# A change to a kernel

A Trainium2 kernel in raw Bass. Each change is traced through the code before it is run; then its result is given, and at the end why.

## The inputs

From the reference program:

~~~python
kernel_name = 'mk_conv_seq_d2_conv_nchw64_b81aa8'
~~~

The reference program's inputs, by name, type and shape:

~~~text
x: float32 [16, 64, 192, 192]
L0_conv_Ws: float32 [9, 64]
L0_conv_bs: float32 [9]
L0_conv_W1: float32 [12, 64]
L0_conv_b1: float32 [12]
L0_conv_W2: float32 [576, 12]
L0_conv_b2: float32 [576]
L0_conv_std_ch: float32 [576]
L0_conv_Wc: float32 [64, 64, 3, 3]
L0_conv_bc: float32 [64]
L1_conv_sw1: float32 [9, 64]
L1_conv_sb1: float32 [9]
L1_conv_sstd1: float32 [9]
L1_conv_cw1_1: float32 [12, 64]
L1_conv_cb1_1: float32 [12]
L1_conv_cw2_1: float32 [576, 12]
L1_conv_cb2_1: float32 [576]
L1_conv_cstd1: float32 [576]
L1_conv_sw2: float32 [9, 64]
L1_conv_sb2: float32 [9]
L1_conv_sstd2: float32 [9]
L1_conv_cw1_2: float32 [12, 64]
L1_conv_cb1_2: float32 [12]
L1_conv_cw2_2: float32 [576, 12]
L1_conv_cb2_2: float32 [576]
L1_conv_cstd2: float32 [576]
~~~

## The kernel

This version passes the check below. Parts that the changes do not touch are left out, as marked.

~~~python
from contextlib import ExitStack
import numpy as np
import concourse.bass as bass
from concourse import mybir
F32 = mybir.dt.float32
BF16 = mybir.dt.bfloat16
ALU = mybir.AluOpType
ACT = mybir.ActivationFunctionType
AX_X = mybir.AxisListType.X
ds = bass.ds
IMAGES, C, H, W = 16, 64, 192, 192
TAPS, MID = 9, 12
P = 128
HALVES = 2
HROWS = H // HALVES
PITCH = W + 1
IMG = (HROWS + 2) * PITCH + 2
ROWS = 4
TILE = ROWS * W
TILES = HROWS // ROWS
CHUNK = TILE // 2
PPITCH = 256
PARTS = 3
# ... lines 24 to 45 stand in the diff
    with ctx:
        def sb(name, shape, dt=F32):
            return ctx.enter_context(nc.sbuf_tensor(name, shape, dt))
        def pb(name, shape):
            return ctx.enter_context(nc.psum_tensor(name, shape, F32))
        def sem(name):
            return ctx.enter_context(nc.semaphore(name))
# ... lines 53 to 60 stand in the diff
        high = sb("high", [P, CHUNK], BF16)
        rest = squares
        middle = sb("middle", [P, CHUNK], BF16)
        filters = sb("filters", [P, 2, CHUNK], BF16)
# ... lines 65 to 76 stand in the diff
        wmean = sb("wmean", [P, DDFS])
        bspatial = sb("bspatial", [1, DDFS, TAPS])
        bmean = sb("bmean", [1, DDFS])
# ... lines 80 to 85 stand in the diff
        cf_mean = sb("cf_mean", [P, 1])
        cf_sq = sb("cf_sq", [P, TAPS])
        cf_var = sb("cf_var", [P, 1])
        cf_std = sb("cf_std", [P, 1])
        cf_inv = sb("cf_inv", [P, 1])
        cf = sb("cf", [P, TAPS])
        spread = [pb(f"spread{i}", [P, ROWS * PPITCH]) for i in range(2)]
# ... lines 93 to 106 stand in the diff
        squares_ready = sem("squares_ready")
        var_ready = sem("var_ready")
        inv_step = sem("inv_step")
        normed_ready = sem("normed_ready")
        high_ready = sem("high_ready")
        rest_ready = sem("rest_ready")
        middle_ready = sem("middle_ready")
        split_ready = sem("split_ready")
        spread_ready = sem("spread_ready")
        product_ready = sem("product_ready")
        sum_step = sem("sum_step")
        acc_ready = sem("acc_ready")
# ... lines 119 to 124 stand in the diff
        hidden_ready = sem("hidden_ready")
        cf_psum = sem("cf_psum")
        cf_step = sem("cf_step")
        cf_std_step = sem("cf_std_step")
        stored = [sem(f"stored{i}") for i in range(2)]
        def added(im, ddf, i=0):
            return im * (TILES * sum(ADDS)) + (TILES * sum(ADDS[:ddf]) + PRIMED) + i * ADDS[ddf]
        def rows(img, r, count, dv):
            return img[:, ds(r * PITCH + dv, count * PITCH)].rearrange("p (r w) -> p r w", w=PITCH)[:, :, 0:W]
        def psum_rows(t, r=0, count=ROWS):
# ... lines 135 to 144 stand in the diff
            step(TILES - 1, TILES // 2 - 1, 1, last=True)
        source = (img_a, img_a, img_b)
# ... lines 147 to 195 stand in the diff
            for par in range(2):
                sp.wait_ge(stored[par], IMAGES * TILES // 2 * HALVES * 16 + PRIMED)
        @block.gpsimd
        def _(pool):
            nc.gpsimd.memset(img_a[:, :], 0.0).then_inc(zeroed, 1)
# ... lines 201 to 222 left out
        def _(act):
            nc.scalar.preload_act_table_set("natural_log_exp_and_others")
            act.wait_ge(weights_ready, 1)
            def invert(m, ddf):
# ... lines 227 to 235 left out
                nc.scalar.activation(rstd[:], rstd[:], ACT.Ln, bias=masks[:, 2:3]).then_inc(inv_step, 1)
                act.wait_ge(inv_step, 4 * m + 3)
                nc.scalar.activation(rstd[:], rstd[:], ACT.Exp, scale=-1.0).then_inc(inv_step, 1)
            def round_parts(m):
                act.wait_ge(normed_ready, m + 1 + PRIMED)
# ... lines 241 to 264 stand in the diff
                        act.wait_ge(acc_ready, im * (2 * TILES) + (ddf - 1) * TILES + i + 1)
                        if ddf == 1:
                            nc.scalar.activation(rows(img_b, i * ROWS + 1, ROWS, 1), psum_rows(acc), ACT.Relu,
                                                 accum_out=sums[:, ds(i, 1)]).then_inc(tile_done, 1)
                        else:
                            nc.scalar.activation(flat(result[:, par, :]), psum_rows(acc),
                                                 ACT.Copy).then_inc(tile_done, 1)
# ... lines 272 to 284 stand in the diff
            nc.vector.memset(wfilt[:], 0.0).then_inc(prep, 1)
            nc.vector.memset(brow, 1.0).then_inc(prep, 1)
            dve.wait_ge(consts_in, 12 * 16)
            nc.vector.tensor_reduce(wmean[:], wspatial[:], AX_X, ALU.add).then_inc(prep, 1)
            nc.vector.tensor_reduce(bmean[:], bspatial[:], AX_X, ALU.add).then_inc(prep, 1)
# ... lines 290 to 316 left out
            def normalise(m, ddf):
                dve.wait_ge(inv_step, 4 * m + 4)
                nc.vector.scalar_tensor_tensor(out=normed[:], in0=p_filt[:, 0:CHUNK], scalar=bcol[:, ddf:ddf + 1],
                                               in1=rstd[:], op0=ALU.add, op1=ALU.mult).then_inc(normed_ready, 1)
            def take_high(m):
                dve.wait_ge(high_ready, m + 1)
                nc.vector.scalar_tensor_tensor(out=rest[:], in0=high[:], scalar=masks[:, 0:1], in1=normed[:],
                                               op0=ALU.mult, op1=ALU.add).then_inc(rest_ready, 1)
            def take_middle(m, par):
# ... lines 326 to 387 stand in the diff
                        for tap in range(TAPS):
                            if tap == 0:
                                dst = prod[:, par, :]
# ... lines 391 to 394 left out
                            else:
                                dst = prod[:, SLOTS[ddf > 0][tap], :]
                            if ddf == 0 and 1 <= tap <= 7 and not first:
                                dve.wait_ge(sum_step, added(im, ddf, i - 1) + tap)
                            if ddf and tap in (1, 3, 4) and not first:
# ... lines 400 to 405 stand in the diff
                                scalar=cf[:, tap:tap + 1], in1=psum_rows(spread[(par + tap) % 2]),
                                op0=ALU.mult, op1=ALU.mult).then_inc(product_ready, 1)
                            if ddf == 0 and not first:
                                if tap == 1:
# ... lines 410 to 435 stand in the diff
            for d in range(DDFS):
                mm = nc.tensor.matmul(p_filt[:, d:d + 1], lhsT=brow[:, d, :], rhs=ident[0:1, 0:1], start=True, stop=True)
            mm.then_inc(bias_psum, 1)
            pe.wait_ge(weights_ready, 1)
            def filt(m, i, ddf):
                pe.wait_ge(normed_ready, m + PRIMED)
                for chunk in range(2):
                    mm = nc.tensor.matmul(flat(p_filt[:, 0:CHUNK]), lhsT=wfilt[:, ddf, chunk, :],
                                          rhs=rows(source[ddf], i * ROWS + 2 * chunk + 1, 2, 1),
                                          start=(chunk == 0), stop=(chunk == 1))
                mm.then_inc(filt_ready, 1)
            def variance(m):
                pe.wait_ge(squares_ready, m + 1)
                nc.tensor.matmul(p_var[:, 0:CHUNK], lhsT=wvar[:], rhs=squares[:], start=True,
                                 stop=True).then_inc(var_ready, 1)
            def add(slot, chunk, start=False, stop=False):
# ... lines 452 to 474 stand in the diff
                            pe.wait_ge(tile_done, base + i + PRIMED)
                            add(slot2, 0, start=True)
# ... lines 477 to 483 left out
                        if tap == 6:
                            add(SLOTS[1][8], 1)
                        if tap == 7:
                            pe.wait_ge(sum_step, added(im, ddf, i) + ADDS[ddf])
# ... lines 488 to 546 stand in the diff
           L1_conv_cw1_2, L1_conv_cb1_2, L1_conv_cw2_2, L1_conv_cb2_2, L1_conv_cstd2):
# ... lines 548 to 550 left out
    a = np.asarray
    wspatial = np.zeros((P, DDFS, TAPS), f32)
# ... lines 553 to 559 stand in the diff
            (L0_conv_Ws, L0_conv_bs, L0_conv_W1, L0_conv_b1, L0_conv_W2, L0_conv_b2, L0_conv_std_ch),
            (L1_conv_sw1, L1_conv_sb1, L1_conv_cw1_1, L1_conv_cb1_1, L1_conv_cw2_1, L1_conv_cb2_1, L1_conv_cstd1),
# ... lines 562 to 588 stand in the diff
    for chunk in range(2):
        for part in range(PARTS):
            masks[chunk * 64 + part * 18:chunk * 64 + part * 18 + 18, 0] = -1.0 if part > 0 else 0.0
            masks[chunk * 64 + part * 18:chunk * 64 + part * 18 + 18, 1] = -1.0 if part > 1 else 0.0
            for half in range(HALVES):
# ... lines 594 to 601 stand in the diff
    nc = bacc.Bacc("TRN2", target_bir_lowering=False, num_devices=1)
# ... lines 603 to 608 left out
~~~

## The check

Each version is built for the chip and then run in the instruction-level simulator with its race detector on. The run must end, and the outputs must be finite and agree with the reference within bounds. A version can fail by a data race, a semaphore race, a deadlock, NaN or inf, wrong values, a read of memory that it has not written, or a refusal by the build. The simulator fills memory that was never written with NaN and refuses most reads of bytes that still belong to an earlier tile. The race detector takes semaphore waits and drains, with what follows from them, as order. Queue order serves between TensorE's matmuls and transposes, except in the row-tile case below; on another engine it does not order a compute instruction's write after an earlier compute instruction's read, whatever the distance. It also counts as data races, when nothing orders them, two engines on one PSUM bank and 32-partition quadrant, reads included; two matmuls from different row tiles of one tiling mode into one bank and quadrant; and two Pool instructions in which different Q7 cores both read or both write the same 16 partitions, the cores being counted from each operand's start partition. A wait on an engine's compute instruction covers its earlier compute instructions. Most reads of SBUF or PSUM bytes last written under another tensor's name are refused, padding included.

## Change 1, to the kernel above

~~~diff
--- before.py
+++ after.py
@@ -24,22 +24,25 @@
 FILTERS = PARTS * HALVES * TAPS
 DDFS = 3
 PER_IMAGE = DDFS * TILES
-PIECE_ENDS = (24, 48, 72, 88, 96)
-PIECES = len(PIECE_ENDS)
-PIECE_STARTS = (0,) + PIECE_ENDS[:-1]
+PIECE = 2 * ROWS
+PIECES = HROWS // PIECE
 SLOPE = 0.1
 EPS = 1e-10
 TINY = 2.0 ** -63
 STD_SPATIAL = 1.4142135623730951 / 3
 CF_STEPS = 9
-PRIMED = 1
+PRIMED = 2
 RESIDUAL = "residual"
 ADDED = ((1, 2, 3, 4, 5, 6, 7), (1, 3, 4, 6, 7), (RESIDUAL, 1, 3, 4, 6, 7))
 SLOTS = ({1: 2, 2: 3, 3: 4, 4: 5, 5: 6, 6: 7, 7: 8}, {1: 2, 3: 3, 4: 4, 6: 2, 7: 3, 5: 7, 8: 8})
 TAP2_SLOTS = (5, 6)
 ADDS = tuple(len(a) for a in ADDED)
-CONV_SUMS = HROWS // 2 + 1
-CONV_GROUPS = HROWS // 2
+PAIRS = H // 2
+HPAIRS = PAIRS // 2
+BLOCKS = 6
+CONV_GROUPS = TILES
+CONV_SUMS = CONV_GROUPS + 1
+HOME = CONV_SUMS * 2 * 16
 def ddf_stack_kernel(nc, x, wspatial_in, bspatial_in, w1_in, b1_in, w2_in, tabs_in, wconv_in, bconv_in,
                      ident_in, wvar_in, wcopy_in, masks_in, out):
     ctx = ExitStack()
@@ -53,8 +56,10 @@
         img_a = sb("img_a", [P, IMG])
         img_b = sb("img_b", [P, IMG])
         prod = sb("prod", [P, 9, TILE])
-        wcopy_f32 = prod[:, 0:3, :].rearrange("p a n -> p (a n)")
+        wcopy_f32 = prod[:, 0:2, :].rearrange("p a n -> p (a n)")[:, 0:TAPS * P]
         result = sb("result", [P, 2, TILE])
+        conv_pairs = sb("conv_pairs", [P, HALVES, CHUNK])
+        conv_rows = sb("conv_rows", [P, TILE])
         squares = sb("squares", [P, CHUNK])
         rstd = sb("rstd", [P, CHUNK])
         normed = sb("normed", [P, CHUNK])
@@ -65,12 +70,12 @@
         wfilt = sb("wfilt", [P, DDFS, 2, P])
         wvar = sb("wvar", [P, P])
         ident = sb("ident", [P, P])
-        wcopy = sb("wcopy", [P, 2 * TAPS, P], BF16)
-        wconv = sb("wconv", [P, TAPS, P])
+        wcopy = sb("wcopy", [P, TAPS, P], BF16)
+        wconv = sb("wconv", [P, BLOCKS, P])
         bconv = sb("bconv", [P, 1])
         w1 = sb("w1", [P, DDFS, 32])
         b1 = sb("b1", [32 * DDFS, 1])
-        w2 = sb("w2", [32 * DDFS, TAPS, P])
+        w2 = sb("w2", [32 * DDFS, TAPS, C])
         tabs = sb("tabs", [P, 3, DDFS, TAPS])
         masks = sb("masks", [P, 4])
         wspatial = sb("wspatial", [P, DDFS, TAPS])
@@ -80,6 +85,7 @@
         brow = prod[0:1, 8, 0:DDFS * P].rearrange("p (d m) -> p d m", d=DDFS)
         bcol = sb("bcol", [P, DDFS])
         sums = sb("sums", [P, CONV_SUMS])
+        x_sums = sb("x_sums", [P, PIECES])
         pooled = sb("pooled", [P, 1])
         hidden = sb("hidden", [32 * DDFS, 1])
         cf_raw = sb("cf_raw", [P, TAPS])
@@ -93,14 +99,18 @@
         acc = pb("acc", [P, ROWS * PPITCH])
         p_filt = pb("p_filt", [P, 512])
         p_var = pb("p_var", [P, 512])
+        p_cf = p_filt[:, CHUNK:CHUNK + TAPS]
+        p_hidden = p_var[:, CHUNK:CHUNK + 1]
         consts_in = sem("consts_in")
         zeroed = sem("zeroed")
         prep = sem("prep")
         bias_rows = sem("bias_rows")
         bias_psum = sem("bias_psum")
         weights_ready = sem("weights_ready")
-        x_in = [sem(f"x_in{i}") for i in range(PIECES)]
+        x_in = sem("x_in")
         x_summed = sem("x_summed")
+        edge_zeroed = sem("edge_zeroed")
+        paired = [sem(f"paired{i}") for i in range(2)]
         halo_a = sem("halo_a")
         halo_b = sem("halo_b")
         filt_ready = sem("filt_ready")
@@ -119,6 +129,8 @@
         total_ready = sem("total_ready")
         tile_done = sem("tile_done")
         conv_ready = sem("conv_ready")
+        conv_staged = sem("conv_staged")
+        conv_home = [sem(f"conv_home{i}") for i in range(2)]
         conv_stored = sem("conv_stored")
         pooled_ready = sem("pooled_ready")
         hidden_psum = sem("hidden_psum")
@@ -135,10 +147,15 @@
             return t[:, r * PPITCH:(r + count) * PPITCH].rearrange("p (r w) -> p r w", w=PPITCH)[:, :, 0:W]
         def flat(t):
             return t.rearrange("p (r w) -> p r w", w=W)
-        def tiles(eng, step):
+        def started(i, first):
+            return not isinstance(i, int) or i >= first
+        def tiles(eng, step, peeled=2):
             step(0, 0, 0, edge=True)
             step(1, 0, 1, edge=True)
-            with eng.Fori(1, TILES // 2 - 1) as pair:
+            if peeled == 4:
+                step(2, 1, 0)
+                step(3, 1, 1)
+            with eng.Fori(peeled // 2, TILES // 2 - 1) as pair:
                 step(2 * pair, pair, 0)
                 step(2 * pair + 1, pair, 1)
             step(TILES - 2, TILES // 2 - 1, 0)
@@ -147,49 +164,97 @@
         block = ctx.enter_context(nc.Block())
         @block.sync
         def _(sp):
-            for primed in (normed_ready, product_ready, sum_step, tile_done, *stored):
+            for primed in (normed_ready, product_ready, sum_step, tile_done, conv_staged, conv_stored,
+                           x_in, *stored, *paired, *conv_home):
                 sp.sem_inc(primed, PRIMED)
             for dst, src in ((wspatial[:], wspatial_in), (bspatial[:], bspatial_in), (w1[:], w1_in), (b1[:], b1_in),
                              (w2[:], w2_in), (tabs[:], tabs_in), (wconv[:], wconv_in), (bconv[:], bconv_in),
                              (ident[:], ident_in), (wvar[:], wvar_in), (wcopy_f32, wcopy_in), (masks[:], masks_in)):
                 sp.dma_start(dst, src).then_inc(consts_in, 16)
             def load(image, piece):
+                sp.wait_ge(x_in, (image * PIECES + piece) * (HALVES * 16) + PRIMED)
                 for half in range(HALVES):
-                    lo, hi = PIECE_STARTS[piece], PIECE_ENDS[piece]
-                    if half == 0 and piece == PIECES - 1:
-                        hi += 1
-                    if half == 1 and piece == 0:
-                        lo -= 1
-                    g = half * HROWS
-                    dst = img_a[half * C:(half + 1) * C, (lo + 1) * PITCH + 1:(hi + 1) * PITCH + 1]
+                    above = 1 if isinstance(piece, int) and piece == 0 and half == 1 else 0
+                    below = 1 if isinstance(piece, int) and piece == PIECES - 1 and half == 0 else 0
+                    count = PIECE + above + below
+                    dst = img_a[half * C:(half + 1) * C, ds((piece * PIECE + 1 - above) * PITCH + 1, count * PITCH)]
                     sp.dma_start(dst.rearrange("p (r w) -> p r w", w=PITCH)[:, :, 0:W],
-                                 x[ds(image, 1), :, g + lo:g + hi, :].rearrange("b c r w -> (b c) r w"))\
-                      .then_inc(x_in[piece], 16)
-            def image_body(im, load_next):
+                                 x[ds(image, 1), :, ds(half * HROWS + piece * PIECE - above, count), :]
+                                 .rearrange("b c r w -> (b c) r w")).then_inc(x_in, 16)
+            def pieces(turn):
+                turn(0)
+                with sp.Fori(1, PIECES - 1) as piece:
+                    turn(piece)
+                turn(PIECES - 1)
+            def image_body(im, more):
+                base = im * PER_IMAGE
+                def pair_rows(i, par):
+                    sp.wait_ge(tile_done, base + i + 1 + PRIMED)
+                    for half in range(HALVES):
+                        tile = flat(result[half * C:(half + 1) * C, par, :])
+                        for low in range(2):
+                            slot = 2 * i + half * HPAIRS + low
+                            dst = img_b[(1 - low) * C:(2 - low) * C, ds(slot * PITCH + 1, 2 * PITCH)]
+                            sp.dma_start(dst.rearrange("p (r w) -> p r w", w=PITCH)[:, :, 0:W],
+                                         tile[:, low::2, :]).then_inc(paired[par], 16)
+                def unpair(k, half):
+                    if half == 0:
+                        sp.wait_ge(conv_stored, im * CONV_SUMS + k - 1 + PRIMED)
+                    sp.wait_ge(conv_staged, im * (2 * CONV_GROUPS) + (k - 1) * 2 + half + 1 + PRIMED)
+                    for odd in range(2):
+                        dst = flat(conv_rows[half * C:(half + 1) * C, :])[:, odd::2, :]
+                        sp.dma_start(dst, flat(conv_pairs[odd * C:(odd + 1) * C, half, :]))\
+                          .then_inc(conv_home[half], 16)
+                def unpair_group_0():
+                    sp.wait_ge(conv_stored, im * CONV_SUMS + CONV_GROUPS - 1 + PRIMED)
+                    for part in range(2):
+                        sp.wait_ge(conv_staged, im * (2 * CONV_GROUPS) + (CONV_GROUPS - 1) * 2 + part + 1 + PRIMED)
+                        for half in range(HALVES):
+                            for odd in range(2):
+                                row = (2 if part == half else 0) + odd
+                                sp.dma_start(conv_rows[half * C:(half + 1) * C, row * W:(row + 1) * W],
+                                             conv_pairs[odd * C:(odd + 1) * C, part, half * W:(half + 1) * W])\
+                                  .then_inc(conv_home[part], 16)
+                def ddf1_step(i, pair, par, edge=False, last=False):
+                    if started(i, 3):
+                        unpair(i - 2, 0)
+                    if started(i, 1):
+                        pair_rows(i - 1, 1 - par)
+                    if started(i, 3):
+                        unpair(i - 2, 1)
+                tiles(sp, ddf1_step, 4)
+                unpair(CONV_GROUPS - 2, 0)
+                pair_rows(TILES - 1, 1)
+                unpair(CONV_GROUPS - 2, 1)
+                unpair(CONV_GROUPS - 1, 0)
+                unpair(CONV_GROUPS - 1, 1)
+                unpair_group_0()
                 for img, done, count, signal in (
-                        (img_b, tile_done, im * PER_IMAGE + TILES + PRIMED, halo_b),
-                        (img_a, conv_stored, im * CONV_SUMS + CONV_SUMS, halo_a),
-                        (img_b, tile_done, im * PER_IMAGE + 2 * TILES + PRIMED, halo_b)):
+                        (img_a, conv_stored, im * CONV_SUMS + CONV_SUMS + PRIMED, halo_a),
+                        (img_b, tile_done, base + 2 * TILES + PRIMED, halo_b)):
                     sp.wait_ge(done, count)
                     sp.dma_start(img[0:C, (HROWS + 1) * PITCH + 1:(HROWS + 1) * PITCH + 1 + W],
                                  img[C:P, PITCH + 1:PITCH + 1 + W]).then_inc(signal, 16)
                     sp.dma_start(img[C:P, 1:1 + W],
                                  img[0:C, HROWS * PITCH + 1:HROWS * PITCH + 1 + W]).then_inc(signal, 16)
                 def store(i, par):
-                    sp.wait_ge(tile_done, im * PER_IMAGE + 2 * TILES + i + 1 + PRIMED)
+                    sp.wait_ge(tile_done, base + 2 * TILES + i + 1 + PRIMED)
                     for half in range(HALVES):
                         dst = out[ds(im, 1), :, ds(i * ROWS + half * HROWS, ROWS), :]
                         sp.dma_start(dst.rearrange("b c r w -> (b c) (r w)"),
                                      result[half * C:(half + 1) * C, par, :]).then_inc(stored[par], 16)
-                for piece in range(PIECES):
-                    with sp.Fori(PIECE_STARTS[piece] // ROWS // 2, PIECE_ENDS[piece] // ROWS // 2) as pair:
-                        store(2 * pair, 0)
-                        store(2 * pair + 1, 1)
-                    if load_next:
+                def turn(piece):
+                    if started(piece, 1):
+                        store(2 * piece - 2, 0)
+                        store(2 * piece - 1, 1)
+                    if more:
+                        sp.wait_ge(sum_step, added(im, 2, 2 * piece + 1) + 1)
                         load(im + 1, piece)
+                pieces(turn)
+                store(TILES - 2, 0)
+                store(TILES - 1, 1)
             sp.wait_ge(zeroed, 2)
-            for piece in range(PIECES):
-                load(0, piece)
+            pieces(lambda piece: load(0, piece))
             with sp.Fori(0, IMAGES - 1) as im:
                 image_body(im, True)
             image_body(IMAGES - 1, False)
@@ -241,24 +306,34 @@
                 nc.scalar.activation(high[:], normed[:], ACT.Copy).then_inc(high_ready, 1)
                 act.wait_ge(rest_ready, m + 1)
                 nc.scalar.activation(middle[:], rest[:], ACT.Copy).then_inc(middle_ready, 1)
-            with act.Fori(0, IMAGES) as im:
-                for piece in range(PIECES):
-                    act.wait_ge(x_in[piece], (im + 1) * HALVES * 16)
-                    v = img_a[:, (PIECE_STARTS[piece] + 1) * PITCH + 1:(PIECE_ENDS[piece] + 1) * PITCH + 1]
-                    nc.scalar.activation(v, v, ACT.Copy, accum_out=sums[:, piece:piece + 1]).then_inc(x_summed, 1)
+            def sum_x(image, piece):
+                act.wait_ge(x_in, (image * PIECES + piece + 1) * (HALVES * 16) + PRIMED)
+                v = img_a[:, ds((piece * PIECE + 1) * PITCH + 1, PIECE * PITCH)]
+                nc.scalar.activation(v, v, ACT.Copy, accum_out=x_sums[:, ds(piece, 1)]).then_inc(x_summed, 1)
+            def channel_filters(im, ddf):
+                q = slice(32 * ddf, 32 * ddf + 32)
+                act.wait_ge(hidden_psum, im * DDFS + ddf + 1)
+                nc.scalar.activation(hidden[q, :], p_hidden[q, :], ACT.Relu, bias=b1[q, :],
+                                     scale=1.0 / (H * W)).then_inc(hidden_ready, 1)
+                act.wait_ge(cf_step, (im * DDFS + ddf) * CF_STEPS + 6)
+                nc.scalar.activation(cf_std[:], cf_var[:], ACT.Ln, bias=masks[:, 3:4],
+                                     scale=1.0 / (TAPS - 1)).then_inc(cf_std_step, 1)
+                act.wait_ge(cf_std_step, (im * DDFS + ddf) * 2 + 1)
+                nc.scalar.activation(cf_std[:], cf_std[:], ACT.Exp, scale=0.5).then_inc(cf_std_step, 1)
+            def stage(im, k, half):
+                q = (k - 1) * 2 + half
+                act.wait_ge(conv_ready, im * (2 * CONV_GROUPS) + q + 1)
+                act.wait_ge(conv_home[half], im * HOME + (k - 1) * 32 + PRIMED)
+                nc.scalar.activation(flat(conv_pairs[:, half, :]), psum_rows(acc, 2 * half, 2),
+                                     ACT.Copy).then_inc(conv_staged, 1)
+            def image_body(im, more):
                 for ddf in range(DDFS):
                     base = im * PER_IMAGE + ddf * TILES
-                    invert(base, ddf)
-                    round_parts(base)
-                    q = slice(32 * ddf, 32 * ddf + 32)
-                    act.wait_ge(hidden_psum, im * DDFS + ddf + 1)
-                    nc.scalar.activation(hidden[q, :], acc[q, 0:1], ACT.Relu, bias=b1[q, :],
-                                         scale=1.0 / (H * W)).then_inc(hidden_ready, 1)
-                    act.wait_ge(cf_step, (im * DDFS + ddf) * CF_STEPS + 6)
-                    nc.scalar.activation(cf_std[:], cf_var[:], ACT.Ln, bias=masks[:, 3:4],
-                                         scale=1.0 / (TAPS - 1)).then_inc(cf_std_step, 1)
-                    act.wait_ge(cf_std_step, (im * DDFS + ddf) * 2 + 1)
-                    nc.scalar.activation(cf_std[:], cf_std[:], ACT.Exp, scale=0.5).then_inc(cf_std_step, 1)
+                    if ddf == 1:
+                        invert(base, ddf)
+                        round_parts(base)
+                    if ddf:
+                        channel_filters(im, ddf)
                     def finish(i, pair, par, ddf=ddf, base=base):
                         if ddf == 2:
                             act.wait_ge(stored[par], (im * (TILES // 2) + pair) * (HALVES * 16) + PRIMED)
@@ -272,13 +347,37 @@
                     def step(i, pair, par, edge=False, last=False, ddf=ddf, base=base, finish=finish):
                         if ddf and not edge:
                             finish(i - 2, pair - 1, par)
-                        if not last:
-                            invert(base + i + 1, ddf)
+                        if ddf == 0 and started(i, 3):
+                            stage(im, i - 2, 0)
+                        follows = (ddf if not last else (None, 2, 0 if more else None)[ddf])
+                        if follows is not None:
+                            invert(base + i + 1, follows)
+                        if ddf == 0 and started(i, 3):
+                            stage(im, i - 2, 1)
+                        if follows is not None:
                             round_parts(base + i + 1)
-                    tiles(act, step)
-                    if ddf:
+                        if ddf == 2 and more and par == 0 and started(i, 2):
+                            sum_x(im + 1, pair - 1)
+                        if ddf == 2 and more and last:
+                            sum_x(im + 1, PIECES - 1)
+                    tiles(act, step, 2 if ddf else 4)
+                    if ddf == 0:
+                        for k in range(CONV_GROUPS - 2, CONV_GROUPS + 1):
+                            for half in range(HALVES):
+                                stage(im, k, half)
+                    else:
                         finish(TILES - 2, TILES // 2 - 1, 0)
+                        if ddf == 2 and more:
+                            channel_filters(im + 1, 0)
                         finish(TILES - 1, TILES // 2 - 1, 1)
+            with act.Fori(0, PIECES) as piece:
+                sum_x(0, piece)
+            invert(0, 0)
+            round_parts(0)
+            channel_filters(0, 0)
+            with act.Fori(0, IMAGES - 1) as im:
+                image_body(im, True)
+            image_body(IMAGES - 1, False)
         @block.vector
         def _(dve):
             nc.vector.memset(img_b[:, :], 0.0).then_inc(zeroed, 1)
@@ -326,62 +425,71 @@
                 dve.wait_ge(middle_ready, m + 1)
                 nc.vector.scalar_tensor_tensor(out=filters[:, par, :], in0=middle[:], scalar=masks[:, 1:2],
                                                in1=rest[:], op0=ALU.mult, op1=ALU.add).then_inc(split_ready, 1)
-            with dve.Fori(0, IMAGES) as im:
+            def mean(im, ddf):
+                done, count = ((x_summed, im * PIECES + PIECES),
+                               (conv_stored, im * CONV_SUMS + CONV_SUMS + PRIMED),
+                               (tile_done, im * PER_IMAGE + 2 * TILES + PRIMED))[ddf]
+                dve.wait_ge(done, count)
+                nc.vector.tensor_reduce(pooled[:], (x_sums[:], sums[:, 0:CONV_SUMS], sums[:, 0:TILES])[ddf],
+                                        AX_X, ALU.add).then_inc(pooled_ready, 1)
+            def channel_filters(im, ddf):
+                at = (im * DDFS + ddf) * CF_STEPS
+                dve.wait_ge(cf_psum, im * DDFS + ddf + 1)
+                nc.vector.tensor_tensor(out=cf_raw[:], in0=p_cf, in1=tabs[:, 0, ddf, :],
+                                        op=ALU.add).then_inc(cf_step, 1)
+                dve.wait_ge(cf_step, at + 1)
+                nc.vector.tensor_reduce(cf_mean[:], cf_raw[:], AX_X, ALU.add).then_inc(cf_step, 1)
+                dve.wait_ge(cf_step, at + 2)
+                nc.vector.tensor_scalar(cf_mean[:], cf_mean[:], -1.0 / TAPS, None, ALU.mult).then_inc(cf_step, 1)
+                dve.wait_ge(cf_step, at + 3)
+                nc.vector.tensor_scalar(cf_raw[:], cf_raw[:], cf_mean[:, 0:1], None, ALU.add).then_inc(cf_step, 1)
+                dve.wait_ge(cf_step, at + 4)
+                nc.vector.tensor_tensor(out=cf_sq[:], in0=cf_raw[:], in1=cf_raw[:],
+                                        op=ALU.mult).then_inc(cf_step, 1)
+                dve.wait_ge(cf_step, at + 5)
+                nc.vector.tensor_reduce(cf_var[:], cf_sq[:], AX_X, ALU.add).then_inc(cf_step, 1)
+                dve.wait_ge(cf_std_step, (im * DDFS + ddf) * 2 + 2)
+                nc.vector.tensor_scalar(cf_std[:], cf_std[:], EPS, None, ALU.add).then_inc(cf_step, 1)
+                dve.wait_ge(cf_step, at + 7)
+                nc.vector.reciprocal(cf_inv[:], cf_std[:]).then_inc(cf_step, 1)
+                dve.wait_ge(cf_step, at + 8)
+                nc.vector.scalar_tensor_tensor(out=cf[:], in0=cf_raw[:], scalar=cf_inv[:, 0:1],
+                                               in1=tabs[:, 1, ddf, :], op0=ALU.mult,
+                                               op1=ALU.mult).then_inc(cf_step, 1)
+                dve.wait_ge(cf_step, at + 9)
+            def image_body(im, more):
                 def total(i, par):
                     dve.wait_ge(sum_step, added(im, 0, i) + ADDS[0])
                     nc.vector.tensor_tensor(out=result[:, par, :], in0=prod[:, par, :], in1=result[:, par, :],
                                             op=ALU.add).then_inc(total_ready, 1)
                 def leaky(i, par):
                     dve.wait_ge(total_ready, im * TILES + i + 1)
-                    nc.vector.scalar_tensor_tensor(out=rows(img_b, i * ROWS + 1, ROWS, 1), in0=flat(result[:, par, :]),
-                                                   scalar=SLOPE, in1=flat(result[:, par, :]), op0=ALU.mult,
+                    nc.vector.scalar_tensor_tensor(out=result[:, par, :], in0=result[:, par, :],
+                                                   scalar=SLOPE, in1=result[:, par, :], op0=ALU.mult,
                                                    op1=ALU.max).then_inc(tile_done, 1)
-                def conv_store(group, r, count, bank, column, wait=True):
-                    if wait:
-                        dve.wait_ge(conv_ready, im * CONV_GROUPS + group + 1)
-                    nc.vector.scalar_tensor_tensor(out=rows(img_a, r + 1, count, 1), in0=psum_rows(acc, bank, count),
+                def conv_store(r, at, count, column, homes):
+                    for half in range(HALVES):
+                        dve.wait_ge(conv_home[half], im * HOME + homes * 32 + PRIMED)
+                    nc.vector.scalar_tensor_tensor(out=rows(img_a, r + 1, count, 1),
+                                                   in0=flat(conv_rows[:, at * W:(at + count) * W]),
                                                    scalar=bconv[:, 0:1], in1=rows(img_a, r + 1, count, 1),
                                                    op0=ALU.add, op1=ALU.add,
                                                    accum_out=sums[:, ds(column, 1)]).then_inc(conv_stored, 1)
                 for ddf in range(DDFS):
                     base = im * PER_IMAGE + ddf * TILES
-                    done, count = ((x_summed, im * PIECES + PIECES), (conv_stored, im * CONV_SUMS + CONV_SUMS),
-                                   (tile_done, im * PER_IMAGE + 2 * TILES + PRIMED))[ddf]
-                    dve.wait_ge(done, count)
-                    nc.vector.tensor_reduce(pooled[:], sums[:, 0:(PIECES, CONV_SUMS, TILES)[ddf]], AX_X,
-                                            ALU.add).then_inc(pooled_ready, 1)
-                    normalise(base, ddf)
-                    take_high(base)
-                    take_middle(base, 0)
-                    at = (im * DDFS + ddf) * CF_STEPS
-                    dve.wait_ge(cf_psum, im * DDFS + ddf + 1)
-                    nc.vector.tensor_tensor(out=cf_raw[:], in0=acc[:, 512:512 + TAPS], in1=tabs[:, 0, ddf, :],
-                                            op=ALU.add).then_inc(cf_step, 1)
-                    dve.wait_ge(cf_step, at + 1)
-                    nc.vector.tensor_reduce(cf_mean[:], cf_raw[:], AX_X, ALU.add).then_inc(cf_step, 1)
-                    dve.wait_ge(cf_step, at + 2)
-                    nc.vector.tensor_scalar(cf_mean[:], cf_mean[:], -1.0 / TAPS, None, ALU.mult).then_inc(cf_step, 1)
-                    dve.wait_ge(cf_step, at + 3)
-                    nc.vector.tensor_scalar(cf_raw[:], cf_raw[:], cf_mean[:, 0:1], None, ALU.add).then_inc(cf_step, 1)
-                    dve.wait_ge(cf_step, at + 4)
-                    nc.vector.tensor_tensor(out=cf_sq[:], in0=cf_raw[:], in1=cf_raw[:],
-                                            op=ALU.mult).then_inc(cf_step, 1)
-                    dve.wait_ge(cf_step, at + 5)
-                    nc.vector.tensor_reduce(cf_var[:], cf_sq[:], AX_X, ALU.add).then_inc(cf_step, 1)
-                    dve.wait_ge(cf_std_step, (im * DDFS + ddf) * 2 + 2)
-                    nc.vector.tensor_scalar(cf_std[:], cf_std[:], EPS, None, ALU.add).then_inc(cf_step, 1)
-                    dve.wait_ge(cf_step, at + 7)
-                    nc.vector.reciprocal(cf_inv[:], cf_std[:]).then_inc(cf_step, 1)
-                    dve.wait_ge(cf_step, at + 8)
-                    nc.vector.scalar_tensor_tensor(out=cf[:], in0=cf_raw[:], scalar=cf_inv[:, 0:1],
-                                                   in1=tabs[:, 1, ddf, :], op0=ALU.mult,
-                                                   op1=ALU.mult).then_inc(cf_step, 1)
-                    dve.wait_ge(cf_step, at + 9)
-                    if ddf:
-                        dve.wait_ge((halo_a, halo_b)[ddf - 1], im * (32 * ddf) + 32 * ddf)
                     if ddf == 0:
+                        nc.vector.memset(img_b[C:P, PAIRS * PITCH + 1:PAIRS * PITCH + 1 + W], 0.0)\
+                          .then_inc(edge_zeroed, 1)
                         for par in range(2):
                             dve.wait_ge(stored[par], im * (TILES // 2 * HALVES * 16) + PRIMED)
+                    else:
+                        mean(im, ddf)
+                        if ddf == 1:
+                            normalise(base, ddf)
+                            take_high(base)
+                            take_middle(base, 0)
+                        channel_filters(im, ddf)
+                        dve.wait_ge((halo_a, halo_b)[ddf - 1], im * 32 + 32)
                     def step(i, pair, par, edge=False, last=False, ddf=ddf, base=base):
                         n = base + i
                         first = edge and par == 0
@@ -400,6 +508,8 @@
                                 dve.wait_ge(sum_step, added(im, ddf, i - 1) + ADDED[ddf].index({1: 6, 3: 7, 4: 4}[tap]) + 1)
                             if ddf and tap in (6, 7):
                                 dve.wait_ge(sum_step, added(im, ddf, i) + ADDED[ddf].index({6: 1, 7: 3}[tap]) + 1)
+                            if ddf == 0 and tap == 8:
+                                dve.wait_ge(paired[par], (im * (TILES // 2) + pair) * (2 * HALVES * 16) + PRIMED)
                             dve.wait_ge(spread_ready, n * TAPS + tap + 1)
                             nc.vector.scalar_tensor_tensor(
                                 out=flat(dst), in0=rows(source[ddf], i * ROWS + tap // 3, ROWS, tap % 3),
@@ -410,26 +520,36 @@
                                     total(i - 1, 1 - par)
                                 if tap == 2:
                                     leaky(i - 1, 1 - par)
-                            if ddf == 0 and not edge and tap in (6, 8):
-                                k = tap // 8
-                                conv_store(2 * i - 4 + k, i * ROWS - 7 + 2 * k, 2, 2 * k, 2 * i - 4 + k)
-                            if not last:
+                            if ddf == 0 and tap == 0 and started(i, 4):
+                                conv_store(4 * (i - 3) - 2, 0, ROWS, i - 3, i - 3)
+                            follows = (ddf if not last else (None, 2, 0 if more else None)[ddf])
+                            if follows is not None:
                                 if tap == 5:
-                                    normalise(n + 1, ddf)
+                                    normalise(n + 1, follows)
                                 if tap == 6:
                                     take_high(n + 1)
                                 if tap == 7:
                                     take_middle(n + 1, 1 - par)
-                    tiles(dve, step)
+                    tiles(dve, step, 2 if ddf else 4)
                     if ddf == 0:
                         dve.wait_ge(product_ready, (base + TILES) * TAPS + PRIMED)
                         total(TILES - 1, 1)
                         leaky(TILES - 1, 1)
-                        for k in range(3):
-                            g = CONV_GROUPS - 4 + k
-                            conv_store(g, HROWS - 7 + 2 * k, 2, 2 * (k % 2), g)
-                        conv_store(CONV_GROUPS - 1, HROWS - 1, 1, 2, CONV_GROUPS - 1)
-                        conv_store(CONV_GROUPS - 1, 0, 1, 3, CONV_GROUPS, wait=False)
+                        for k in range(CONV_GROUPS - 3, CONV_GROUPS):
+                            conv_store(4 * k - 2, 0, ROWS, k, k)
+                        conv_store(0, 0, 2, 0, CONV_SUMS)
+                        conv_store(HROWS - 2, 2, 2, CONV_GROUPS, CONV_SUMS)
+                    if ddf == 2 and more:
+                        mean(im + 1, 0)
+                        channel_filters(im + 1, 0)
+            mean(0, 0)
+            normalise(0, 0)
+            take_high(0)
+            take_middle(0, 0)
+            channel_filters(0, 0)
+            with dve.Fori(0, IMAGES - 1) as im:
+                image_body(im, True)
+            image_body(IMAGES - 1, False)
         @block.tensor
         def _(pe):
             pe.wait_ge(bias_rows, DDFS * 2 * PARTS * HALVES)
@@ -452,23 +572,38 @@
                 return nc.tensor.matmul(psum_rows(acc, 2 * chunk, 2), lhsT=ident[:],
                                         rhs=flat(prod[:, slot, chunk * CHUNK:(chunk + 1) * CHUNK]),
                                         start=start, stop=stop)
-            with pe.Fori(0, IMAGES) as im:
+            def channel_filters(im, ddf):
+                q = slice(32 * ddf, 32 * ddf + 32)
+                pe.wait_ge(pooled_ready, im * DDFS + ddf + 1)
+                nc.tensor.matmul(p_hidden[q, :], lhsT=w1[:, ddf, :], rhs=pooled[:], start=True,
+                                 stop=True).then_inc(hidden_psum, 1)
+                pe.wait_ge(hidden_ready, im * DDFS + ddf + 1)
+                for half in range(HALVES):
+                    for tap in range(TAPS):
+                        mm = nc.tensor.matmul(p_cf[half * C:(half + 1) * C, tap:tap + 1], lhsT=w2[q, tap, :],
+                                              rhs=hidden[q, :], start=True, stop=True)
+                mm.then_inc(cf_psum, 1)
+            def convolve(slot, count, out_ap, blocks=range(BLOCKS)):
+                for block in blocks:
+                    mm = nc.tensor.matmul(out_ap, lhsT=wconv[:, block, :],
+                                          rhs=rows(img_b, slot + block // 3, count, block % 3),
+                                          start=(block == 0), stop=(block == BLOCKS - 1))
+                return mm
+            def image_body(im, more):
+                def group(k, half, blocks=range(BLOCKS)):
+                    if blocks[0] == 0:
+                        pe.wait_ge(conv_staged, im * (2 * CONV_GROUPS) + (k - 1) * 2 + half - 1 + PRIMED)
+                    mm = convolve(2 * k - 1 + half * HPAIRS, 2, psum_rows(acc, 2 * half, 2), blocks)
+                    if blocks[-1] == BLOCKS - 1:
+                        mm.then_inc(conv_ready, 1)
                 for ddf in range(DDFS):
                     base = im * PER_IMAGE + ddf * TILES
-                    done, count = ((x_summed, im * PIECES + PIECES), (conv_stored, im * CONV_SUMS + CONV_SUMS),
-                                   (tile_done, im * PER_IMAGE + 2 * TILES + PRIMED))[ddf]
-                    pe.wait_ge(done, count)
-                    filt(base, 0, ddf)
-                    variance(base)
-                    q = slice(32 * ddf, 32 * ddf + 32)
-                    pe.wait_ge(pooled_ready, im * DDFS + ddf + 1)
-                    nc.tensor.matmul(acc[q, 0:1], lhsT=w1[:, ddf, :], rhs=pooled[:], start=True,
-                                     stop=True).then_inc(hidden_psum, 1)
-                    pe.wait_ge(hidden_ready, im * DDFS + ddf + 1)
-                    for tap in range(TAPS):
-                        mm = nc.tensor.matmul(acc[:, 512 + tap:513 + tap], lhsT=w2[q, tap, :], rhs=hidden[q, :],
-                                              start=True, stop=True)
-                    mm.then_inc(cf_psum, 1)
+                    if ddf == 1:
+                        pe.wait_ge(conv_stored, im * CONV_SUMS + CONV_SUMS + PRIMED)
+                        filt(base, 0, ddf)
+                        variance(base)
+                    if ddf:
+                        channel_filters(im, ddf)
                     def accumulate(i, par, tap, ddf=ddf, base=base):
                         slot2 = TAP2_SLOTS[par]
                         if tap == 1:
@@ -488,59 +623,61 @@
                             add(par, 0, stop=True)
                         if tap == 8:
                             add(par, 1, stop=True).then_inc(acc_ready, 1)
-                    def convolve(group, r, count, bank, taps):
-                        for tap in taps:
-                            mm = nc.tensor.matmul(psum_rows(acc, bank, count), lhsT=wconv[:, tap, :],
-                                                  rhs=rows(img_b, r + tap // 3, count, tap % 3),
-                                                  start=(tap == 0), stop=(tap == TAPS - 1))
-                        return mm
                     def step(i, pair, par, edge=False, last=False, ddf=ddf, base=base,
-                             accumulate=accumulate, convolve=convolve):
+                             accumulate=accumulate, group=group):
                         n = base + i
                         pe.wait_ge(split_ready, n + 1)
                         for tap in range(TAPS):
                             first = edge and par == 0 and tap < 2
                             pe.wait_ge(product_ready, n * TAPS + (0 if first else tap - 1) + PRIMED)
                             for chunk in range(2):
+                                c = slice(chunk * P // 2, (chunk + 1) * P // 2)
                                 mm = nc.tensor.matmul(psum_rows(spread[(par + tap) % 2], 2 * chunk, 2),
-                                                      lhsT=wcopy[:, chunk * TAPS + tap, :],
-                                                      rhs=flat(filters[:, par, :]), start=True, stop=True)
+                                                      lhsT=wcopy[c, tap, :], rhs=flat(filters[c, par, :]),
+                                                      start=True, stop=True)
                             mm.then_inc(spread_ready, 1)
-                            if tap == 0 and not last:
-                                filt(n + 1, i + 1, ddf)
-                            if tap == 2 and not last:
-                                variance(n + 1)
+                            follows = (ddf if not last else (None, 2, 0 if more else None)[ddf])
+                            if follows is not None:
+                                if tap == 0:
+                                    if last and ddf == 2:
+                                        pe.wait_ge(x_summed, (im + 1) * PIECES + 1)
+                                    filt(n + 1, 0 if last else i + 1, follows)
+                                if tap == 2:
+                                    variance(n + 1)
                             if ddf and not (edge and par == 0):
                                 accumulate(i - 1, 1 - par, tap)
-                            if ddf == 0 and not edge and tap < 8:
-                                if tap == 0:
-                                    pe.wait_ge(tile_done, n - 1 + PRIMED)
-                                lo, hi = (0, 3, 5, 7, 9, 12, 14, 16)[tap], (3, 5, 7, 9, 12, 14, 16, 18)[tap]
-                                for k in range(2):
-                                    taps = [t - TAPS * k for t in range(lo, hi) if t // TAPS == k]
-                                    if not taps:
-                                        continue
-                                    if k == 1 and taps[0] == 0:
-                                        pe.wait_ge(tile_done, n + PRIMED)
-                                    mm = convolve(0, i * ROWS - 7 + 2 * k, 2, 2 * k, taps)
-                                    if taps[-1] == TAPS - 1:
-                                        mm.then_inc(conv_ready, 1)
-                    tiles(pe, step)
+                            if ddf == 0 and tap < 5 and started(i, 3):
+                                group(i - 2, 1, ((0,), (1,), (2,), (3, 4), (5,))[tap])
+                            if ddf == 0 and tap >= 5 and started(i, 2):
+                                if tap == 5:
+                                    for p, count in ((par, pair), (1 - par, pair if par == 0 else pair + 1)):
+                                        pe.wait_ge(paired[p], (im * (TILES // 2) + count) * (2 * HALVES * 16) + PRIMED)
+                                group(i - 1, 0, ((0,), (1, 2), (3,), (4, 5))[tap - 5])
+                    tiles(pe, step, 2 if ddf else 4)
+                    if ddf == 0:
+                        group(CONV_GROUPS - 2, 1)
+                        pe.wait_ge(paired[1], (im + 1) * (TILES // 2 * 2 * HALVES * 16) + PRIMED)
+                        group(CONV_GROUPS - 1, 0)
+                        group(CONV_GROUPS - 1, 1)
+                        pe.wait_ge(conv_staged, im * (2 * CONV_GROUPS) + 2 * CONV_GROUPS - 3 + PRIMED)
+                        convolve(HPAIRS - 1, 2, psum_rows(acc, 0, 2)).then_inc(conv_ready, 1)
+                        pe.wait_ge(conv_staged, im * (2 * CONV_GROUPS) + 2 * CONV_GROUPS - 2 + PRIMED)
+                        pe.wait_ge(edge_zeroed, im + 1)
+                        convolve(0, 1, psum_rows(acc, 2, 1))
+                        convolve(PAIRS - 1, 1, psum_rows(acc, 3, 1)).then_inc(conv_ready, 1)
+                    if ddf == 2 and more:
+                        channel_filters(im + 1, 0)
                     if ddf:
                         pe.wait_ge(product_ready, (base + TILES) * TAPS + PRIMED)
                         for tap in range(TAPS):
                             accumulate(TILES - 1, 1, tap)
-                    else:
-                        every = range(TAPS)
-                        for k in range(3):
-                            if k == 1:
-                                pe.wait_ge(tile_done, base + TILES + PRIMED)
-                            pe.wait_ge(conv_stored, im * CONV_SUMS + CONV_GROUPS - 4 + k - 1)
-                            convolve(0, HROWS - 7 + 2 * k, 2, 2 * (k % 2), every).then_inc(conv_ready, 1)
-                        pe.wait_ge(conv_stored, im * CONV_SUMS + CONV_GROUPS - 2)
-                        pe.wait_ge(halo_b, im * 64 + 32)
-                        convolve(0, HROWS - 1, 1, 2, every)
-                        convolve(0, 0, 1, 3, every).then_inc(conv_ready, 1)
+            pe.wait_ge(x_summed, 1)
+            filt(0, 0, 0)
+            variance(0)
+            channel_filters(0, 0)
+            with pe.Fori(0, IMAGES - 1) as im:
+                image_body(im, True)
+            image_body(IMAGES - 1, False)
 def kernel(x, L0_conv_Ws, L0_conv_bs, L0_conv_W1, L0_conv_b1, L0_conv_W2, L0_conv_b2, L0_conv_std_ch,
            L0_conv_Wc, L0_conv_bc, L1_conv_sw1, L1_conv_sb1, L1_conv_sstd1, L1_conv_cw1_1, L1_conv_cb1_1,
            L1_conv_cw2_1, L1_conv_cb2_1, L1_conv_cstd1, L1_conv_sw2, L1_conv_sb2, L1_conv_sstd2,
@@ -553,7 +690,7 @@
     bspatial = np.zeros((1, DDFS, TAPS), f32)
     w1 = np.zeros((P, DDFS, 32), f32)
     b1 = np.zeros((32 * DDFS, 1), f32)
-    w2 = np.zeros((32 * DDFS, TAPS, P), f32)
+    w2 = np.zeros((32 * DDFS, TAPS, C), f32)
     tabs = np.zeros((P, 3, DDFS, TAPS), f32)
     tabs[:, 2, 0, :] = STD_SPATIAL
     for d, (ws, bs, u1, c1, u2, c2, std) in enumerate((
@@ -562,27 +699,31 @@
             (L1_conv_sw2, L1_conv_sb2, L1_conv_cw1_2, L1_conv_cb1_2, L1_conv_cw2_2, L1_conv_cb2_2, L1_conv_cstd2))):
         bspatial[0, d] = a(bs)
         b1[32 * d:32 * d + MID, 0] = a(c1)
+        w2[32 * d:32 * d + MID] = a(u2).reshape(C, TAPS, MID).transpose(2, 1, 0)
         for half in range(HALVES):
             h = slice(half * C, (half + 1) * C)
             wspatial[h, d] = a(ws).T
             w1[h, d, :MID] = a(u1).T
-            w2[32 * d:32 * d + MID, :, h] = a(u2).reshape(C, TAPS, MID).transpose(2, 1, 0)
             tabs[h, 0, d] = a(c2).reshape(C, TAPS)
             tabs[h, 1, d] = a(std).reshape(C, TAPS)
     tabs[:, 2, 1, :] = a(L1_conv_sstd1)
     tabs[:, 2, 2, :] = a(L1_conv_sstd2)
-    wconv = np.zeros((P, TAPS, P), f32)
+    wconv = np.zeros((P, BLOCKS, P), f32)
     bconv = np.zeros((P, 1), f32)
-    for half in range(HALVES):
-        h = slice(half * C, (half + 1) * C)
-        wconv[h, :, h] = a(L0_conv_Wc).transpose(1, 2, 3, 0).reshape(C, TAPS, C)
-        bconv[h, 0] = a(L0_conv_bc)
+    for t in range(2):
+        bconv[t * C:(t + 1) * C, 0] = a(L0_conv_bc)
+        for late in range(2):
+            for s in range(2):
+                du = 2 * late + s - t
+                if 0 <= du < 3:
+                    for dv in range(3):
+                        wconv[s * C:(s + 1) * C, late * 3 + dv, t * C:(t + 1) * C] = a(L0_conv_Wc)[:, :, du, dv].T
     ident = np.eye(P, dtype=f32)
     wvar = np.zeros((P, P), f32)
     for chunk in range(2):
         for r in range(FILTERS, P // 2):
             wvar[chunk * 64 + r, chunk * 64 + r] = 1.0
-    wcopy = np.zeros((P, 2 * TAPS, P), f32)
+    wcopy = np.zeros((P, TAPS, P), f32)
     masks = np.zeros((P, 4), f32)
     masks[:, 2] = EPS
     masks[:, 3] = TINY
@@ -594,8 +735,8 @@
                 r = chunk * 64 + part * 18 + half * TAPS
                 wvar[r:r + TAPS, r:r + TAPS] = 1.0 / (TAPS - 1)
                 for tap in range(TAPS):
-                    wcopy[r + tap, chunk * TAPS + tap, half * C:(half + 1) * C] = 1.0
-    wcopy = wcopy.reshape(P, 2 * TAPS * P)
+                    wcopy[r + tap, tap, half * C:(half + 1) * C] = 1.0
+    wcopy = wcopy.reshape(P, TAPS * P)
     arrays = {"x": np.ascontiguousarray(a(x)), "wspatial": wspatial, "bspatial": bspatial, "w1": w1, "b1": b1,
               "w2": w2, "tabs": tabs, "wconv": wconv, "bconv": bconv, "ident": ident, "wvar": wvar,
               "wcopy": wcopy, "masks": masks}
~~~

### Trace

1. Hunks in order.
- Constants: PIECE 8, PIECES 12, PRIMED 2, PAIRS 96, HPAIRS 48, CONV_GROUPS 24, CONV_SUMS 25, HOME 800.
- SBUF: `conv_pairs`, `conv_rows` and `x_sums` added; `wcopy`, `wconv` and `w2` shrunk; `wcopy_f32` now sits in two `prod` slots.
- PSUM names: `p_cf` becomes columns 384 to 392 of `p_filt`, `p_hidden` becomes column 384 of `p_var`; both were in `acc`.
- Semaphores: one `x_in`; `edge_zeroed`, `paired`, `conv_staged`, `conv_home` added.
- `tiles` can peel four steps.
- SP: piece loads in a loop, row pairing into `img_b`, unpairing into `conv_rows`, halos, stores.
- ACT: `sum_x`, `channel_filters`, `stage`, a prologue before the image loop.
- DVE: `mean`, `channel_filters`, `leaky` in place in `result`, `conv_store` from `conv_rows`, a prologue.
- PE: `channel_filters`, paired convolution with six blocks, half-array `spread` matmuls, a prologue.
- Host: `w2`, `wconv`, `wcopy` repacked.

2. Space. New bytes per partition: 3072 + 3072 + 48 = 6192. Removed: `wcopy` 2304, `wconv` 1536, `w2` 2304, `sums` 96, in total 6240. The sum falls by 48 bytes. `wcopy_f32` needs 1152 elements and two slots give 1536. Space closes.

3. Banks. CHUNK is 384 fp32, so `p_cf` ends at column 393 of 512 and `p_hidden` at 385. Each fits. PSUM still has 2 + 2 + 2 + 1 + 1 = 8 banks.

4. Do the `spread` matmuls put two row tiles in one bank? Chunk 0 reads partitions 0 to 63 and writes rows 0 and 1, which is 512 fp32, the first bank. Chunk 1 reads partitions 64 to 127 and writes the second bank. Both `spread` tensors keep the same pairing of tile and bank, so no two row tiles meet. `.then_inc(spread_ready, 1)` is on the last matmul, and a wait on it covers the earlier one.

5. Does writing `p_cf` meet DVE's read of `p_filt` in `normalise`? PE writes `p_cf` only after `pe.wait_ge(hidden_ready, ...)`. At the start ACT issues `invert(0, 0)`, `round_parts(0)`, then `channel_filters(0, 0)`. In `round_parts` ACT waits `normed_ready`, incremented by `normalise`, and then `rest_ready`. So `hidden_ready` 1 comes after DVE's read of `p_filt`. It closes at the `normed_ready` wait.

6. Does writing `p_hidden` meet the read of `p_var`? The printed PE lines at the start are:
`pe.wait_ge(x_summed, 1)`, `filt(0, 0, 0)`, `variance(0)`, `channel_filters(0, 0)`.
`variance(0)` waits `squares_ready` 1, writes `p_var[:, 0:CHUNK]` and increments `var_ready`. `channel_filters(0, 0)` then waits only `pe.wait_ge(pooled_ready, 1)` and writes `p_hidden[0:32, :]`, column 384 of the same bank, quadrant 0.

7. Who reads the variance, and when? The body of `invert` between its first line and the `Ln` of `rstd` is left out. Its tail increments `inv_step` to 4m + 4 and `normalise` takes `rstd` of all 128 partitions after `inv_step`. The variance result can reach `rstd` only by a read of `p_var` that follows `variance(0)`, so that read comes after `var_ready`, over partitions 0 to 31 too.

8. Does `pooled_ready` 1 come after that read? DVE's start is `mean(0, 0)`, then `normalise(0, 0)`. `mean` waits `x_summed` for 12, and its `tensor_reduce` increments `pooled_ready`. The 12 increments of `x_summed` come from `with act.Fori(0, PIECES) as piece: sum_x(0, piece)`, which ACT issues before `invert(0, 0)`. So `pooled_ready` 1 depends on nothing after the variance. DVE's first wait on `inv_step` is in `normalise`, after `mean`. PE may therefore pass `pooled_ready` straight after the variance matmul, while the reader, released by that same matmul, is on `p_var`. Neither the unseen lines of `invert` nor another wait of PE can order them: PE's next wait is `hidden_ready`, behind the write.

9. Does the column distance help? The Trainium skill's PSUM page says that two engines on one bank and 32-partition quadrant collide whatever columns they touch, that the hardware does not arbitrate, and that it needs a semaphore by bank and quadrant. The check counts this as a data race. The reverse order does not hold either, since ACT waits `hidden_psum` only after `invert` and `round_parts`.

10. Does it recur? At ddf 1 the order is again `filt(base, 0, ddf)`, `variance(base)`, `channel_filters(im, ddf)`, with DVE's `mean(im, 1)` ahead of `normalise(base, 1)`. PE writes quadrant 1 against the read of `p_var`, unordered likewise. At ddf 2, and for the next image's ddf 0, the variance goes out at tap 2 of the last step. DVE runs `normalise(n + 1, follows)` at tap 5, before product 6, and PE at tap 8 waits for product 7, so the read has been completed there. Those two uses are ordered; the start and each ddf 1 are not.

11. The remaining places, briefly. `conv_home`: k runs from 1 to 23 with 32 per half, 736, and group 0 adds 4 × 16 = 64 to each, which makes 800, equal to HOME. `conv_staged`: 23 × 2 + 2 = 48 per image if group 0 is staged as k = 24, and ACT's range ends at CONV_GROUPS, so that agrees. `conv_stored`: k from 1 to 23 plus two edge stores give 25. `paired`: 12 pairs × 4 DMAs × 16 per image and parity, matching `TILES // 2 * 2 * HALVES * 16`. In `load` both DMAs of a piece share `x_in`, and the next piece waits for the full count first, so no early count is possible.

12. Is there a build refusal ahead? `p_cf[half * C:(half + 1) * C, ...]` starts at partitions 0 and 64 with 64 output partitions; `w2[q, tap, :]` and `hidden[q, :]` start together at 0, 32 or 64. Those starts are legal. `conv_pairs` and `conv_rows` are written by ACT and by DMA before being read, behind `conv_staged` and `conv_home`.

13. Weighing. The counts traced agree, and no refusal or hang was found. The unordered write of `p_hidden` against the read of `p_var` in the first image's prologue is met first and lacks order on every schedule, so the race detector is expected to report it. Forecast: a data race, in the form of a PSUM bank conflict.

Verdict before the run: it fails with a data race (chance of passing: 6 in 100).

### Result

The version failed with a data race.

~~~text
PsumBankConflict: PSUM bank conflict (core 0): Activation READ(p_var) and the earlier PE WRITE(p_var) both use PSUM bank 7, partitions 0-31, and nothing orders them: the earlier instruction is PE instruction #7 and engine Activation is only synchronized with PE instructions through #6.
Prior Instruction I-6530 :  PE Matmult wait:S[pooled_ready]>=1 out=[dt.float32@p_var_set+384:[[512, 32], [1, 1]]] in=[dt.float32@pooled_set:[[1, 128], [1, 1]], dt.float32@w1_set:[[96, 128], [1, 32]]] start_tensor_calc=True stop_tensor_calc=True tile_size=(128, 32) tile_position=(0, 0)  update:S[hidden_psum]++1
Current Instruction I-1338 : ACT Activation wait:S[normed_ready]>=2 out=[dt.float32@rstd_set:[[384, 128], [1, 384]]] in=[dt.float32@p_var_set:[[512, 128], [1, 384]], dt.float32@masks_set+3:[[4, 128], [1, 1]], 1, 0] func=ActivationFunctionType.Ln  update:S[inv_step]++1
~~~

## Trying a fix

Steps 6 to 8 found it: PE #7 writes `p_var_set+384`, bank 7, behind `pooled_ready` only, unordered with ACT's `Ln`. PE must await `normed_ready`. The same slip in `p_filt`: the next `filt` can overtake DVE's `p_cf` read; PE must await its `cf_step`.

~~~diff
--- before.py
+++ after.py
@@ -576,4 +576,5 @@
                 q = slice(32 * ddf, 32 * ddf + 32)
                 pe.wait_ge(pooled_ready, im * DDFS + ddf + 1)
+                pe.wait_ge(normed_ready, im * PER_IMAGE + ddf * TILES + 1 + PRIMED)
                 nc.tensor.matmul(p_hidden[q, :], lhsT=w1[:, ddf, :], rhs=pooled[:], start=True,
                                  stop=True).then_inc(hidden_psum, 1)
@@ -584,4 +585,5 @@
                                               rhs=hidden[q, :], start=True, stop=True)
                 mm.then_inc(cf_psum, 1)
+                pe.wait_ge(cf_step, (im * DDFS + ddf) * CF_STEPS + 1)
             def convolve(slot, count, out_ap, blocks=range(BLOCKS)):
                 for block in blocks:
~~~

`normalise` follows `inv_step` 4m + 4, hence ACT's read, and precedes DVE's `channel_filters` at every use, so the first wait closes the race without a cycle. The second needs only the DVE instruction released by `cf_psum`, and puts every later `filt` behind it. No space or count changes. The remaining risk is another fault hidden behind the first, perhaps in left-out Pool lines; a pass is more likely. Chance of passing: 82 in 100.

The patched version passed the check.

The run confirms that the patched version, not run on a chip, has no reported conflict. By the code both waits cure their faults, though no run tested the `cf_step` wait alone. The `normed_ready` wait is one choice, not the only one: a wait on `inv_step` for 4m + 4 would order the hidden matmul after ACT's read too. At ddf 0's start and at ddf 1 the hidden matmul can no longer overlap ACT's variance read. The `cf_step` wait also holds tap 0's first `spread` matmuls; placed before that step's `filt`, it would spare them.

## Why change 1 failed

The deciding rule, stated by the PSUM page of the Trainium skill and enforced by the check, goes by bank and 32-partition quadrant, whatever the column. The first kernel kept the hidden value and the channel filters in `acc`, in other banks than `p_var` and `p_filt`.

A run on a chip could go wrong: by that page an overlap raises error 1004 and colliding reads mostly return wrong data. No chip run is shown.

The trace in hindsight. The forecast was right, by the real cause. Steps 6 to 9 decided it and hold. Step 10 numbers its products in two ways: DVE runs `normalise` between the products of taps 5 and 6, and PE at tap 8 waits for the product of tap 6, the seventh, so the order it draws still holds. Step 7 rested on left-out lines of `invert`; the message settles it, as the read of `p_var` is ACT's Ln.

Step 5 is incomplete. It closes only the write of `p_cf` against `normalise`. After that write PE runs tap 0 of the first step, and `filt(1, 1, 0)` needs only `normed_ready` 3, which `normalise(0, 0)` already gave. It writes the `p_filt` bank while DVE may still read `p_cf`: a second conflict, which no run showed. The patched version closes it by the `cf_step` wait, and the ddf 1 recurrence of step 10 by the `normed_ready` wait.

To carry over. When a small PSUM result is moved into spare columns of a bank another tensor uses, check every access of that bank and quadrant by another engine, around the new write and the new read alike, for waits or drains that order it, directly or through other engines; free columns do not help.
